# A change to a kernel

A Trainium2 kernel in raw Bass. Each change is traced through the code before it is run; then its result is given, and at the end why.

## The inputs

From the reference program:

~~~python
kernel_name = 'mk_decoder_preln_d1_seqx_r4_f9e012'
~~~

The reference program's inputs, by name, type and shape:

~~~text
x: float32 [1, 2048, 256]
ctx_1024: float32 [1, 1601, 256]
mask_BxSxS2_bf1: bool [1, 2048, 1601]
L0_attn_Wq: float32 [256, 256]
L0_attn_bq: float32 [256]
L0_attn_Wv: float32 [256, 256]
L0_attn_bv: float32 [256]
L0_attn_anomaly_matrix: float32 [256, 256]
L0_xattn_Wq: float32 [256, 256]
L0_xattn_Wkv: float32 [256, 512]
L0_xattn_Wo: float32 [256, 256]
L0_ffn_W1: float32 [4, 256, 1024]
L0_ffn_b1: float32 [4, 1024]
L0_ffn_W2: float32 [4, 1024, 256]
L0_ffn_b2: float32 [4, 256]
L0_ffn_Wg: float32 [256, 4]
L0_ffn_bg: float32 [4]
~~~

## The kernel

This version passes the check below. Parts that the changes do not touch are left out, as marked.

~~~python
from contextlib import ExitStack
import numpy as np
import concourse.bass as bass
from concourse import mybir
ALU = mybir.AluOpType
ACT = mybir.ActivationFunctionType
AX = mybir.AxisListType
F32 = mybir.dt.float32
F32R = mybir.dt.float32r
F16 = mybir.dt.float16
BF16 = mybir.dt.bfloat16
U8 = mybir.dt.uint8
I32 = mybir.dt.int32
U32 = mybir.dt.uint32
P = 128
N = 2048
D = 256
C = D // P
T = N // P
M = 1601
H = 4
HD = D // H
KB = 402
MP = 4 * KB
MC = -(-M // P)
MLAST = M - (MC - 1) * P
NB = N // 512
E = 4
DF = 1024
FC = DF // P
EPS = 1e-5
PAD_BIAS = -3.38e38
MAX_CAP = 3.0e38
MASKED = 3.4e38
REGION = N + P
SPARE = E * REGION
REC = D + 4
BLOCKS = T + E - 1
XROWS = SPARE + E * P
V_TOP = 4096.0
SELF_TOP = 16384.0
P_TOP = 16384.0
XHALF = 2 * 512
RING = 4
NOBODY = 65536.0
WE = 2 * C * DF
NG = -(-MC // 4)
XG = [range(4 * g, min(4 * g + 4, MC)) for g in range(NG)]
BANKS = {("x", 2, 2): 0, ("x", 2, 3): 1, ("xn",): 2, ("x", 3, 0): 0, ("xq",): 2, ("qs",): 2,
# ... lines 50 to 53 left out
def stage_of(use):
    if use[0] in ("s", "sum"):
        return 0
    if use[0] in ("xn", "xq", "qs") or (use[0] == "x" and (use[1] < 2 or use[1:] in ((2, 0), (2, 1)))):
        return 1
    return 2
def build(nc, io):
    with ExitStack() as ctx:
        emit(nc, io, ctx)
def emit(nc, io, ctx):
    def sb(name, shape, dt, on=None):
        return (on or ctx).enter_context(nc.sbuf_tensor(name, shape, dt))
    def sem(name):
        return ctx.enter_context(nc.semaphore(name))
    u_dram = nc.dram_tensor("u_dram", [T, P, 2 * C, P], F32, kind="Internal").ap()
    rows_dram = nc.dram_tensor("rows_dram", [XROWS, REC], F32, kind="Internal").ap()
    w1_dram = nc.dram_tensor("w1_dram", [2, T, P, 512], F32, kind="Internal").ap()
    w2_dram = nc.dram_tensor("w2_dram", [2, T, P, 512], F32, kind="Internal").ap()
    scores = ctx.enter_context(nc.psum_tensor("scores", [P, 4, 512], F32))
    flip = ctx.enter_context(nc.psum_tensor("flip", [P, 3, 512], F32))
    self_out = flip[:, 2, :]
    cross_out = ctx.enter_context(nc.psum_tensor("cross_out", [P, 512], F32))
# ... lines 76 to 119 left out
    vals_self = sb("vals_self", [P, T, 2, D], F16, keep)
    exp_self = sb("exp_self", [P, N], F32, keep)
    ps_self = sb("ps_self", [P, 4, 2, 512], F16, keep)
    constants_set = sem("constants_set")
    x_rows_loaded = [sem(f"x_rows_loaded{g}") for g in range(4)]
    biases_loaded = sem("biases_loaded")
    pro = ExitStack()
    w_raw = sb("w_raw", [P, 3, C, D], F32, pro)
    w_self = sb("w_self", [P, 3, 2, C, D], F32R, pro)
    x_all = sb("x_all", [P, T, D], F32, pro)
    mixed = sb("mixed", [P, 2, 2, C, D], F32R, pro)
    mixed_bias = sb("mixed_bias", [P, 2, C], F32, pro)
    u_out = sb("u_out", [P, 4, 2 * C, P], F32R, pro)
    v_tmp = sb("v_tmp", [P, 2, D], F32, pro)
    v_bound = sb("v_bound", [P, 6], F32, pro)
    bound16 = sb("bound16", [P, 1], BF16, pro)
    stats_pro = sb("stats_pro", [P, T, 6], F32, pro)
    mv_pro = sb("mv_pro", [P, T, 2], F32, pro)
    var_eps = sb("var_eps", [P, T], F32, pro)
    rstd_pro = sb("rstd_pro", [P, T], F32, pro)
    std_pro = sb("std_pro", [P, T], F32, pro)
    norm_eps = sb("norm_eps", [P, T], F32, pro)
    norm_inv = sb("norm_inv", [P, T], F32, pro)
    row_scale = sb("row_scale", [P, T], F32, pro)
    bq_col = sb("bq_col", [P, C], F32, pro)
    bv_row = sb("bv_row", [P, D], F32, pro)
    pro.close()
    keys_cross = sb("keys_cross", [P, 2, H, MP], F32R, keep)
    vals_cross = sb("vals_cross", [P, MC, H, 2, HD], F16, keep)
    pro2 = ExitStack()
    w2_raw = sb("w2_raw", [P, 4, C, D], F32, pro2)
    wk_dup = sb("wk_dup", [P, 2, C, H, 2, HD], F32R, pro2)
    wv_cross = sb("wv_cross", [P, 2, C, D], F32R, pro2)
    ctx_raw = sb("ctx_raw", [P, C, KB], F32, pro2)
    ctx_t = sb("ctx_t", [P, 2, C, MP], F32R, pro2)
    v_f32 = sb("v_f32", [P, MC, D], F32, pro2)
    v_max = sb("v_max", [P, 2, 4], F32, pro2)
    v_top = sb("v_top", [P, 2], F32, pro2)
    pro2.close()
    loop = ExitStack()
    u_tile = sb("u_tile", [P, 2 * C, P], F32R, loop)
    x_tile = sb("x_tile", [P, D], F32, loop)
    w_piece = sb("w_piece", [P, 2, 512], F32R, loop)
    w_high = sb("w_high", [P, 2, 512], F32R, loop)
    mask_tile = sb("mask_tile", [P, M], U8, loop)
    mask_bias = sb("mask_bias", [P, MP], BF16, loop)
# ... lines 166 to 211 left out
    pro_flipped = sem("pro_flipped")
    pro_xt_hi = sem("pro_xt_hi")
    pro_xt_lo = sem("pro_xt_lo")
    wq_flipped = sem("wq_flipped")
    mixed_ready = sem("mixed_ready")
    mixed_hi = sem("mixed_hi")
    mixed_lo = sem("mixed_lo")
    bias_mixed = sem("bias_mixed")
    mixed_bias_set = sem("mixed_bias_set")
    pro_u_ready = sem("pro_u_ready")
    u_hi_ready = sem("u_hi_ready")
    u_lo_ready = sem("u_lo_ready")
    u_stored = sem("u_stored")
    pro_v_ready = sem("pro_v_ready")
    pro_v_biased = sem("pro_v_biased")
    pro_v_hi = sem("pro_v_hi")
    bound_step = sem("bound_step")
    bound_summed = sem("bound_summed")
    bound_rooted = sem("bound_rooted")
    self_scale_step = sem("self_scale_step")
    pro_v_lo = sem("pro_v_lo")
    prologue_done = sem("prologue_done")
    cross_w_loaded = sem("cross_w_loaded")
    cross_w_hi = sem("cross_w_hi")
    cross_w_lo = sem("cross_w_lo")
    ctx_loaded = sem("ctx_loaded")
    ctx_hi = sem("ctx_hi")
    ctx_lo = sem("ctx_lo")
    cross_k_ready = sem("cross_k_ready")
    cross_k_hi = sem("cross_k_hi")
    cross_k_lo = sem("cross_k_lo")
    cross_v_ready = sem("cross_v_ready")
    cross_v_copied = sem("cross_v_copied")
    v_max_part = sem("v_max_part")
    v_top_ready = sem("v_top_ready")
    norm_step = sem("norm_step")
    v_pool_step = sem("v_pool_step")
    v_scale_step = sem("v_scale_step")
# ... lines 250 to 349 left out
    def bank(use):
        return BANKS[use]
    GROUPS = N // 512
    def value_chunks(n):
        return range(MC * n // (2 * H), MC * (n + 1) // (2 * H))
    block = ctx.enter_context(nc.Block())
    CONSTANTS = 15
    MIDDLE = 5
    def run_pipeline(eng, body, tiles=1):
        for j in (0, 1, 2):
            body(j, j)
        with eng.Fori(3, T - tiles, tiles) as j:
            for n in range(tiles):
                body(j + n, MIDDLE)
        for j in (T - 1, T, T + 1):
            body(j, j)
    def run_blocks(eng, body):
        for b in range(RING + 1):
            body(b, b)
        with eng.Fori(RING + 1, BLOCKS - 1 - RING, RING) as b:
            for n in range(RING):
                body(b + n, RING + 1 + n)
        for b in (BLOCKS - 2, BLOCKS - 1, BLOCKS):
            body(b, b)
    @block.sync
    def _(sp):
# ... lines 376 to 381 left out
        sp.dma_start(bq_col[:, :], io["bq"].rearrange("(c p) -> p c", p=P), allow_slow_non_contiguous=True).then_inc(biases_loaded, 16)
        sp.dma_start(bv_row[:, :], bass.AP(io["bv"].tensor, 0, [[0, P], [1, D]])).then_inc(biases_loaded, 16)
        sp.dma_start(bg_row[:, :], bass.AP(io["bg"].tensor, 0, [[0, P], [1, E]])).then_inc(biases_loaded, 16)
        sp.dma_start(wg[:, :, :], io["Wg"].rearrange("(c p) e -> p c e", p=P)).then_inc(biases_loaded, 16)
        wkv = io["Wkv"].rearrange("(c p) n -> p c n", p=P)
        sp.dma_start(w2_raw[:, 0, :, :], wkv[:, :, 0:D]).then_inc(cross_w_loaded, 16)
        sp.dma_start(w2_raw[:, 1, :, :], wkv[:, :, D:2 * D]).then_inc(cross_w_loaded, 16)
        sp.dma_start(w2_raw[:, 2, :, :], io["xWq"].rearrange("(c p) n -> p c n", p=P)).then_inc(cross_w_loaded, 16)
        sp.dma_start(w2_raw[:, 3, :, :], io["Wo"].rearrange("(c p) n -> p c n", p=P)).then_inc(cross_w_loaded, 16)
        def store_u(g):
            sp.wait_ge(u_lo_ready, C * (g + 1))
            sp.wait_ge(u_hi_ready, C * (g + 1))
            sp.dma_start(u_dram[4 * g:4 * g + 4].rearrange("t p c s -> p t c s"), u_out[:, :, :, :].bitcast(F32)).then_inc(u_stored, 16)
        ctx_v = io["ctxT"].rearrange("(c p) m -> p c m", p=P)
        for g in range(GROUPS):
            lo, hi = g * KB, min((g + 1) * KB, M)
            if g:
                sp.wait_ge(ctx_lo, g)
            sp.dma_start(ctx_raw[:, :, 0:hi - lo], ctx_v[:, :, lo:hi]).then_inc(ctx_loaded, 16)
            if g:
                store_u(g - 1)
        store_u(GROUPS - 1)
        sp.wait_ge(u_stored, 16 * GROUPS)
        sp.wait_ge(cross_w_lo, 4)
        def loads_a(t):
            sp.dma_start(u_tile[:, :, :].bitcast(F32), u_dram[bass.ds(t, 1), :, :, :].rearrange("a p c s -> p (a c) s")).then_inc(u_loaded, 16)
        def loads_x(t):
            sp.dma_start(x_tile[:, :], io["x"][bass.ds(t * P, P), :]).then_inc(x_loaded, 16)
        def loads_m(t):
            sp.dma_start(mask_tile[:, :], io["mask"][bass.ds(t * P, P), :]).then_inc(mask_loaded, 16)
        w1_pieces = io["W1"].rearrange("e (q r) (s f) -> (e q) (r s) f", q=4, s=2)
        w2_pieces = io["W2"].rearrange("e (q r p) d -> (e q) p r d", q=4, p=P)
        def load_piece(t):
            sp.dma_start(w_piece[:, 0, :].bitcast(F32), w1_pieces[bass.ds(t, 1), :, :].rearrange("a p f -> p (a f)")).then_inc(piece_loaded, 16)
            sp.dma_start(w_piece[:, 1, :].bitcast(F32).rearrange("p (r d) -> p r d", r=2),
                         w2_pieces[bass.ds(t, 1), :, :, :].rearrange("a p r d -> p (a r) d")).then_inc(piece_loaded, 16)
        def keep_piece(t):
            for part, held in ((0, w_high), (1, w_piece)):
                sp.dma_start(w1_dram[part, bass.ds(t, 1), :, :].rearrange("a p f -> p (a f)"), held[:, 0, :].bitcast(F32)).then_inc(piece_kept, 16)
                sp.dma_start(w2_dram[part, bass.ds(t, 1), :, :].rearrange("a p f -> p (a f)"), held[:, 1, :].bitcast(F32)).then_inc(piece_kept, 16)
        regions = rows_dram[0:SPARE, :].rearrange("(e b p) c -> b p e c", e=E, p=P)
        def first_pads():
            sp.dma_start(regions[0, :, :, :], pads[:, :].unsqueeze(1).broadcast_to([P, E, REC])).then_inc(pads_out, 16)
        def pad_block(t):
            sp.wait_ge(pads_out, 16 * t)
            sp.dma_start(regions[bass.ds(t, 1), :, :, :].rearrange("a p e c -> p (a e) c"),
                         pads[:, :].unsqueeze(1).broadcast_to([P, E, REC])).then_inc(pads_out, 16)
# ... lines 429 to 459 left out
        def load_w1(e):
            whole = w1s[:, e * WE:(e + 1) * WE].bitcast(F32).rearrange("p (two c f) -> p two c f", two=2, c=C)
            for part in range(2):
                sp.dma_start(whole[:, part, :, :], w1_parts[part, e, :, :, :].rearrange("c p f -> p c f")).then_inc(w1_loaded, 16)
        def load_w2(e):
            whole = w2s[:, e * WE:(e + 1) * WE].bitcast(F32).rearrange("p (two q f) -> p two q f", two=2, q=4)
            for part in range(2):
                sp.dma_start(whole[:, part, :, :], w2_parts[part, e, :, :, :].rearrange("q p f -> p q f")).then_inc(w2_loaded, 16)
# ... lines 468 to 484 left out
        def load_rows(b, k):
            if k >= 1:
                sp.wait_ge(rows_loaded, 16 * b)
            row = sp.value_load(table[0:1, 0, bass.ds(b, 1)], min_val=0, max_val=XROWS - P)
            sp.dma_start(rows[:, k % RING, :], rows_dram[bass.ds(row, P), :]).then_inc(rows_loaded, 16)
        for b in range(2):
            load_rows(b, b)
        def blocks(b, k):
            if k < BLOCKS - 2:
                if k >= 2:
                    sp.wait_ge(f_base, b - 1)
                    sp.wait_ge(f_who, b - 1)
                load_rows(b + 2, k + 2)
# ... lines 498 to 500 left out
    def _(pool):
# ... lines 502 to 529 left out
        for g in range(4):
            if g == 2:
                pool.wait_ge(bound_step, 3)
                pool.tensor_tensor(v_bound[:, 2:3], v_bound[:, 1:2], plus_half[:, 0:1], ALU.pow).then_inc(bound_rooted, 1)
            cols = slice(4 * g, 4 * g + 4)
            pool.wait_ge(pro_var_ready, g + 1)
            pool.tensor_tensor(rstd_pro[:, cols], var_eps[:, cols], minus_half[:, cols], ALU.pow).then_inc(pro_powers, 1)
            pool.tensor_tensor(std_pro[:, cols], mv_pro[:, cols, 1], plus_half[:, cols], ALU.pow).then_inc(pro_powers, 1)
        pool.wait_ge(v_max_part, 4)
        pool.partition_all_reduce(v_max[:, 1, :], v_max[:, 0, :], P, bass.bass_isa.ReduceOp.max).then_inc(v_pool_step, 1)
# ... lines 540 to 593 left out
            def norm(b, k):
                pool.wait_ge(f_eps, b + 1)
                pool.tensor_tensor(rs_f[:, 1:2], rs_f[:, 0:1], minus_half[:, 0:1], ALU.pow).then_inc(f_rstd, 1)
                if k >= RING:
                    pool.wait_ge(f_stored, 16 * (b - RING + 1))
                pool.wait_ge(rows_loaded, 16 * (b + 1))
                pool.tensor_copy(who[:, k % RING, :], rows[:, k % RING, D:D + 1]).wait_op(constants_set, CONSTANTS, "sem-ge").then_inc(f_who, 1)
# ... lines 601 to 616 left out
    def _(pe):
        def three(out, lhs, rhs, first=True, last=True):
            n = 0
            for c in range(C):
                for a, b in ((0, 0), (0, 1), (1, 0)):
                    mm = pe.matmul(out, lhs(a, c), rhs(b, c), start=(n == 0 and first), stop=(n == 3 * C - 1 and last))
                    n += 1
            return mm
        def self_u(g):
            for o in range(C):
                if g == 0:
                    pe.wait_ge(mixed_lo, 2)
                    pe.wait_ge(bound_step, 3)
                    pe.wait_ge(mixed_bias_set, 2)
                pe.wait_ge(pro_xt_lo, C * (g + 1))
                if g:
                    pe.wait_ge(u_lo_ready, C * (g - 1) + o + 1)
                out = self_out if o == 0 else cross_out
                three(out[:, :], lambda a, c: mixed[:, 1, a, c, o * P:(o + 1) * P],
                      lambda b, c: keys_self[:, b, c, g * 512:(g + 1) * 512]).then_inc(pro_u_ready, 1)
        pe.wait_ge(constants_set, CONSTANTS)
        def flip_x_pro(g):
            for c in range(C):
                if g:
                    pe.wait_ge(rows_scaled, 4 * (g + 1))
                    pe.wait_ge(pro_xt_lo, C * (g - 1) + c + 1)
                for n in range(4):
                    if g == 0:
                        pe.wait_ge(rows_scaled, n + 1)
                    tr = pe.transpose(flip[:, c, n * P:(n + 1) * P], x_all[:, 4 * g + n, c * P:(c + 1) * P], ident[:, :])
                tr.then_inc(pro_flipped, 1)
# ... lines 648 to 658 left out
        def self_v(g):
            for n in range(4):
                if g == 0:
                    pe.wait_ge(self_w_lo, 3)
                pe.wait_ge(pro_xt_lo, C * (g + 1))
                if g and n % 2 == 0:
                    pe.wait_ge(pro_v_biased, 4 * (g - 1) + n + 2)
                three(scores[:, 2 + n // 2, (n % 2) * D:(n % 2 + 1) * D],
                      lambda a, c: keys_self[:, a, c, (4 * g + n) * P:(4 * g + n + 1) * P],
                      lambda b, c: w_self[:, 1, b, c, :]).then_inc(pro_v_ready, 1)
# ... lines 669 to 685 left out
        for o in range(C):
            n = 0
            for c in range(C):
                for part in range(2):
                    mm = pe.matmul(cross_out[:, 16 + o:17 + o], w_self[:, 0, part, c, o * P:(o + 1) * P].bitcast(F32),
                                   mixed_bias[:, 0, c:c + 1], start=(n == 0), stop=(n == 3))
                    n += 1
        mm.then_inc(bias_mixed, 1)
# ... lines 694 to 699 left out
        for m in range(MC):
            rows = P if m < MC - 1 else MLAST
            if m == 0:
                pe.wait_ge(cross_w_lo, 2)
            pe.wait_ge(ctx_lo, (m * P + rows - 1) // KB + 1)
            if m >= 2:
                pe.wait_ge(cross_v_copied, m - 1)
            three(flip[0:rows, m % 2, 0:D], lambda a, c: ctx_t[:, a, c, m * P:m * P + rows],
                  lambda b, c: wv_cross[:, b, c, :]).then_inc(cross_v_ready, 1)
        for g in range(4):
            for h in range(H):
# ... lines 711 to 714 left out
                else:
                    pe.wait_ge(pro_v_biased, 4 * GROUPS)
                three(scores[:, h, 0:KB], lambda a, c: wk_dup[:, a, c, h, :, :],
                      lambda b, c: ctx_t[:, b, c, g * KB:(g + 1) * KB]).then_inc(cross_k_ready, 1)
        pe.wait_ge(cross_k_lo, 4 * H)
        def self_scores(j, k, n):
            if n == 0:
                pe.wait_ge(u_loaded, 16 * (j + 1))
            if k >= 2:
                pe.wait_ge(cross_max_half if n < 2 else cross_max_ready, 4 * (j - 1))
            elif k == 1:
                pe.wait_ge(self_exp, 1 + n // 2)
            three(scores[:, n, :], lambda a, c: u_tile[:, a * C + c, :],
                  lambda b, c: keys_self[:, b, c, n * 512:(n + 1) * 512]).then_inc(scores_ready, 1)
        def self_flip(j, k, g):
            use = ("s", g)
            if g % 2 == 0:
                pe.wait_ge(self_exp, 2 * j + g // 2 + 1)
            for n in range(4):
                m = 4 * g + n
                tr = pe.transpose(flip[:, bank(use), n * P:(n + 1) * P], exp_self[:, m * P:(m + 1) * P], ident[:, :])
            tr.then_inc(self_flipped, 1)
        def self_values(j, k, g):
            pe.wait_ge(self_p_lo, 4 * j + g + 1)
            for n in range(4):
                m = 4 * g + n
                for a, b in ((0, 0), (0, 1), (1, 0)):
                    mm = pe.matmul(self_out[:, 0:D], ps_self[:, g, a, n * P:(n + 1) * P], vals_self[:, m, b, :],
                                   start=(m == 0 and a == 0 and b == 0), stop=(m == T - 1 and a == 1))
            mm.then_inc(self_p_used, 1)
        def cross_scores(j, k, h, half):
            if h == 0 and half == 0:
                pe.wait_ge(qt_ready, j)
            if h == 0 and k < T:
                pe.wait_ge(self_exp, 2 * j + half + 1)
            if h > 0 or k >= T:
                pe.wait_ge(cross_max_ready if half else cross_max_half, 4 * (j - 1) + h)
            for n in (2 * half, 2 * half + 1):
                for part in range(2):
                    mm = pe.matmul(scores[:, n, 0:KB], qt[:, h, :], keys_cross[:, part, h, n * KB:(n + 1) * KB],
                                   start=(part == 0), stop=(part == 1))
            mm.then_inc(cross_scores_ready, 1)
        def cross_flip(j, k, h, g):
            use = ("x", h, g)
            t = j - stage_of(use)
            if g % 2 == 0:
                pe.wait_ge(cross_exp_ready, 8 * t + 2 * h + g // 2 + 1)
            for n, m in enumerate(XG[g]):
                rows = P if m < MC - 1 else MLAST
                tr = pe.transpose(flip[0:rows, bank(use), n * P:(n + 1) * P], exp_cross[:, h % 2, m * P:m * P + rows], ident[:, :])
            tr.then_inc(cross_flipped, 1)
        def cross_values(j, k, h, g):
            t = j - (2 if (h, g) in ((2, 0), (2, 1)) else stage_of(("x", h, g)))
            pe.wait_ge(cross_p_lo, 16 * t + 4 * h + g + 1)
            if h == 0 and g == 0 and k >= 2:
                pe.wait_ge(o_summed, t)
            for n, m in enumerate(XG[g]):
                rows = P if m < MC - 1 else MLAST
                pe.matmul(cross_out[:, h * P:(h + 1) * P], ps_cross[0:rows, g, 0, n * P:(n + 1) * P],
                          vals_cross[0:rows, m, h, :, :], start=(m == 0), stop=False, skip_group_check=True)
                mm = pe.matmul(cross_out[:, h * P:h * P + HD], ps_cross[0:rows, g, 1, n * P:(n + 1) * P],
                               vals_cross[0:rows, m, h, 0, :], start=False, stop=(m == MC - 1), skip_group_check=True)
            mm.then_inc(cross_p_used, 1)
        def small(use, j, k, ready, value, filled, work):
            pe.wait_ge(ready, value)
            work(flip[:, bank(use), :]).then_inc(filled, 1)
        def flip_row(src):
            def work(out):
                for c in range(C):
                    tr = pe.transpose(out[:, c * P:(c + 1) * P], src[:, c * P:(c + 1) * P], ident[:, :])
                return tr
            return work
        def flip_queries(out):
            for h in range(H):
                tr = pe.transpose(out[:, h * P:(h + 1) * P], qs[:, h, :, :].bitcast(F32), ident[:, :])
            return tr
        def gate(out):
            for c in range(C):
                mm = pe.matmul(out[:, 0:E], x3t[:, c, :], wg[:, c, :], start=(c == 0), stop=(c == C - 1))
            return mm
        def rank(out):
            pe.matmul(out[:, 0:E], below[:, :], onehot16[:, :], start=True, stop=True)
            return pe.matmul(out[:, E:2 * E], ones[:, :], onehot16[:, :], start=True, stop=True)
# ... lines 798 to 956 left out
        def warm(count):
            for n in range(count):
                pe.transpose(scores[:, 3, 0:P], ident[:, :], ident[:, :])
# ... lines 960 to 962 left out
        def flip_x(b, k):
            pe.wait_ge(f_xn, b + 1)
            for c in range(C):
                tr = pe.transpose(self_out[:, c * P:(c + 1) * P], xn_f[:, c * P:(c + 1) * P], ident[:, :])
            tr.then_inc(f_x_flipped, 1)
# ... lines 968 to 1002 left out
    @block.scalar
    def _(act):
        def copy(out, in_, **kw):
            return act.activation(out, in_, ACT.Copy, **kw)
        act.wait_ge(self_w_loaded, 16 * 3)
        copy(w_self[:, 2, 0, :, :], w_raw[:, 2, :, :]).then_inc(self_w_hi, 1)
        act.wait_ge(wq_flipped, 1)
        copy(w_self[:, 0, 0, :, :], scores[:, 0, :].rearrange("p (c n) -> p c n", c=C)).then_inc(self_w_hi, 1)
        copy(w_self[:, 1, 0, :, :], w_raw[:, 1, :, :]).then_inc(self_w_hi, 1)
        def u_hi(g):
            for o in range(C):
                act.wait_ge(pro_u_ready, C * g + o + 1)
                if g:
                    act.wait_ge(u_stored, 16 * g)
                out = self_out if o == 0 else cross_out
                act.wait_ge(mixed_bias_set, 2)
                act.activation(u_out[:, :, o, :], out[:, :].rearrange("p (t s) -> p t s", t=4), ACT.Identity,
                               bias=mixed_bias[:, 1, o:o + 1]).then_inc(u_hi_ready, 1)
        def xt_hi_pro(g):
            for c in range(C):
                act.wait_ge(pro_flipped, C * g + c + 1)
                copy(keys_self[:, 0, c, g * 512:(g + 1) * 512], flip[:, c, :]).then_inc(pro_xt_hi, 1)
        xt_hi_pro(0)
        act.wait_ge(mixed_ready, 1)
        copy(mixed[:, 0, 0, :, :], scores[:, 1, :].rearrange("p (c n) -> p c n", c=C)).then_inc(mixed_hi, 1)
        act.wait_ge(mixed_ready, 2)
        copy(mixed[:, 1, 0, :, :], scores[:, 0, :].rearrange("p (c n) -> p c n", c=C), scale=1.0 / 16.0).then_inc(mixed_hi, 1)
        for g in range(GROUPS):
            if g < GROUPS - 1:
                xt_hi_pro(g + 1)
            for n in range(4):
                act.wait_ge(pro_v_biased, 4 * g + n + 1)
                act.wait_ge(self_scale_step, 2)
                act.activation(vals_self[:, 4 * g + n, 0, :], v_tmp[:, n % 2, :], ACT.Copy,
                               scale=self_scale[:, 0:1]).then_inc(pro_v_hi, 1)
            u_hi(g)
            if g == 0:
                act.wait_ge(cross_w_loaded, 64)
                for dup in range(2):
                    copy(wk_dup[:, 0, :, :, dup, :], w2_raw[:, 0, :, :].rearrange("p c (h d) -> p c h d", h=H)).then_inc(cross_w_hi, 1)
                for n, w in ((1, wv_cross), (2, wq_cross), (3, wo_cross)):
                    copy(w[:, 0, :, :], w2_raw[:, n, :, :]).then_inc(cross_w_hi, 1)
            act.wait_ge(ctx_loaded, 16 * (g + 1))
            act.wait_ge(v_scale_step, 1)
            copy(ctx_t[:, 0, :, g * KB:min((g + 1) * KB, M)], ctx_raw[:, :, 0:min(KB, M - g * KB)]).then_inc(ctx_hi, 1)
        for m in range(MC):
            rows = P if m < MC - 1 else MLAST
            act.wait_ge(cross_v_ready, m + 1)
            act.wait_ge(v_pool_step, 1)
            copy(v_f32[0:rows, m, :], flip[0:rows, m % 2, 0:D]).then_inc(cross_v_copied, 1)
        act.wait_ge(u_stored, 16 * GROUPS)
        act.wait_ge(u_lo_ready, C * GROUPS)
        act.wait_ge(pro_v_lo, 4 * GROUPS)
        for g in range(4):
            for h in range(H):
                act.wait_ge(cross_k_ready, H * g + h + 1)
                copy(keys_cross[:, 0, h, g * KB:(g + 1) * KB], scores[:, h, 0:KB]).then_inc(cross_k_hi, 1)
                if g >= 2:
                    for m in value_chunks(H * (g - 2) + h):
                        act.wait_ge(v_scale_step, 4)
                        act.activation(vals_cross[:, m, :, 0, :], v_f32[:, m, :].rearrange("p (h d) -> p h d", h=H), ACT.Copy,
                                       scale=v_scale[:, 0:1]).then_inc(cross_v_hi, 1)
        copy(barrier[:, 0:1], ident[:, 0:1]).then_inc(prologue_done, 1)
        act.wait_ge(prologue_done, 3)
        def piece_high(j):
            act.wait_ge(piece_loaded, 32 * (j + 1))
            copy(w_high[:, :, :], w_piece[:, :, :].bitcast(F32)).then_inc(piece_hi, 1)
        def cross_hi(j, k, h, g):
            use = ("x", h, g)
            t = j - stage_of(use)
            act.wait_ge(cross_flipped, 16 * t + 4 * h + g + 1)
            if h + g + k > 3 + 0:
                pass
            w = len(XG[g]) * P
            rows = P if g < NG - 1 else MLAST
            if not (k == 1 and h == 0):
                act.wait_ge(cross_p_used, 16 * t + 4 * h + g - 3)
            copy(ps_cross[0:rows, g, 0, 0:w], flip[0:rows, bank(use), 0:w]).then_inc(cross_p_hi, 1)
        def self_hi(j, k, g):
            act.wait_ge(self_flipped, 4 * j + g + 1)
            if k >= 1:
                act.wait_ge(self_p_used, 4 * j + g - 3)
            copy(ps_self[:, g, 0, :], flip[:, bank(("s", g)), :], scale=P_TOP).then_inc(self_p_hi, 1)
        def body(j, k):
            a, b, c = k < T, 1 <= k <= T, k >= 2
            if c:
                cross_hi(j, k, 2, 2)
            if b:
                act.wait_ge(xn_flipped, j)
                copy(xt[:, 0, :, :], flip[:, bank(("xn",)), 0:D].rearrange("p (c s) -> p c s", c=C)).then_inc(xt_hi, 1)
            if c:
                cross_hi(j, k, 2, 3)
            if a:
                piece_high(j)
            if b:
                act.wait_ge(q_ready, j)
                if k >= 2:
                    act.wait_ge(q_flipped, j - 1)
                copy(qs[:, :, 0, :], flip[:, bank(("xq",)), 0:D].rearrange("p (h d) -> p h d", h=H)).then_inc(qs_hi, 1)
            if c:
                cross_hi(j, k, 3, 0)
# ... lines 1104 to 1128 left out
            if c:
                act.wait_ge(o_flipped, j - 1)
                copy(ot[:, 0, :, :], flip[:, bank(("o",)), 0:D].rearrange("p (c s) -> p c s", c=C)).then_inc(ot_hi, 1)
            if b:
                cross_hi(j, k, 0, 0)
# ... lines 1134 to 1142 left out
            if c:
                act.wait_ge(x3_flipped, j - 1)
                if k > 2:
                    act.wait_ge(gate_ready, j - 2)
                copy(x3t[:, :, :], flip[:, bank(("x3",)), 0:D].rearrange("p (c s) -> p c s", c=C)).then_inc(x3t_ready, 1)
            if b:
                cross_hi(j, k, 1, 2)
# ... lines 1150 to 1157 left out
        def self_exps(j, k, half):
            if half == 0:
                act.wait_ge(self_max, j + 1)
                if k >= 1:
                    act.wait_ge(self_p_used, 4 * j)
                    act.wait_ge(x1_ready, j)
            banks = slice(half * NB // 2, (half + 1) * NB // 2)
            act.activation(exp_self[:, half * N // 2:(half + 1) * N // 2].rearrange("p (n s) -> p n s", n=NB // 2),
                           scores[:, banks, :], ACT.Exp, bias=sneg[:, 0:1],
                           accum_out=sden[:, half:half + 1]).then_inc(self_exp, 1)
        def cross_exp(j, k, h, half):
            if half == 0:
                act.wait_ge(cross_max_ready, 4 * (j - 1) + h + 1)
                if h == 0 and k >= 2:
                    act.wait_ge(o_step, 3 * (j - 1))
            cols = slice(XHALF, MP) if half else slice(0, XHALF)
            act.activation(exp_cross[:, h % 2, cols], exp_cross[:, h % 2, cols], ACT.Exp, bias=xneg[:, h % 2, 1:2],
                           scale=-1.0, accum_out=xden[:, half, h:h + 1]).then_inc(cross_exp_ready, 1)
        run_pipeline(act, body, 2)
        copy(barrier[:, 0:1], ident[:, 0:1]).then_inc(attention_done, 1)
        act.wait_ge(attention_done, 3)
        def blocks(b, k):
            def x_hi_f(b):
                act.wait_ge(f_x_flipped, b + 1)
                copy(xt_f[:, 0, :, :], self_out[:, 0:D].rearrange("p (c s) -> p c s", c=C)).then_inc(f_xt_hi, 1)
            def gelu(b, n):
                act.wait_ge(f_bias, 2 * b + n + 1)
                cols = slice(n * 512, (n + 1) * 512)
                act.activation(hidden[:, cols], hidden[:, cols], ACT.Gelu).then_inc(f_gelu, 1)
            if k == 0:
                x_hi_f(0)
            if k >= 1:
                for n in range(2):
                    act.wait_ge(f_h_flipped, 2 * (b - 1) + n + 1)
                    if k >= 2:
                        act.wait_ge(f_y, b - 1)
                    copy(ht[:, 0, 4 * n:4 * n + 4, :], flip[:, n, :].rearrange("p (c s) -> p c s", c=4)).then_inc(f_ht_hi, 1)
            if k < BLOCKS:
                gelu(b, 0)
# ... lines 1197 to 1202 left out
    def _(dve):
        def low(out, full, hi):
            return dve.tensor_tensor(out, full, hi, ALU.subtract)
        def statistics_pro(g):
            tiles = range(4 * g, 4 * g + 4)
            dve.wait_ge(x_rows_loaded[g], 16)
            for t in tiles:
                dve.bn_stats(stats_pro[:, t, :], x_all[:, t, :]).then_inc(pro_stats, 1)
            dve.wait_ge(pro_stats, 8 * g + 4)
            for t in tiles:
                dve.bn_aggr(mv_pro[:, t, :], stats_pro[:, t, :]).then_inc(pro_stats, 1)
            dve.wait_ge(pro_stats, 8 * g + 8)
            dve.tensor_scalar(var_eps[:, 4 * g:4 * g + 4], mv_pro[:, 4 * g:4 * g + 4, 1], EPS, None, ALU.add).then_inc(pro_var_ready, 1)
        def scale_rows(g):
            cols = slice(4 * g, 4 * g + 4)
            dve.wait_ge(pro_powers, 2 * g + 2)
            dve.scalar_tensor_tensor(out=norms[:, cols], in0=rstd_pro[:, cols], scalar=float(D) ** 0.5, in1=std_pro[:, cols],
                                     op0=ALU.mult, op1=ALU.mult).then_inc(norm_step, 1)
            dve.wait_ge(norm_step, 4 * g + 1)
            dve.tensor_scalar(norm_eps[:, cols], norms[:, cols], 1e-9, None, ALU.add).then_inc(norm_step, 1)
            dve.wait_ge(norm_step, 4 * g + 2)
            dve.reciprocal(norm_inv[:, cols], norm_eps[:, cols]).then_inc(norm_step, 1)
            dve.wait_ge(norm_step, 4 * g + 3)
            dve.tensor_tensor(row_scale[:, cols], norm_inv[:, cols], rstd_pro[:, cols], ALU.mult).then_inc(norm_step, 1)
            dve.wait_ge(norm_step, 4 * g + 4)
            for t in range(4 * g, 4 * g + 4):
                dve.tensor_scalar(x_all[:, t, :], x_all[:, t, :], mv_pro[:, t, 0:1], row_scale[:, t:t + 1],
                                  ALU.subtract, ALU.mult).then_inc(rows_scaled, 1)
        def xt_lo_pro(g):
            for c in range(C):
                dve.wait_ge(pro_xt_hi, C * g + c + 1)
                low(keys_self[:, 1, c, g * 512:(g + 1) * 512], flip[:, c, :],
                    keys_self[:, 0, c, g * 512:(g + 1) * 512].bitcast(F32)).then_inc(pro_xt_lo, 1)
        def u_lo(g):
            for o in range(C):
                dve.wait_ge(u_hi_ready, C * g + o + 1)
                out = self_out if o == 0 else cross_out
                dve.scalar_tensor_tensor(out=u_out[:, :, C + o, :], in0=out[:, :].rearrange("p (t s) -> p t s", t=4),
                                         scalar=mixed_bias[:, 1, o:o + 1], in1=u_out[:, :, o, :].bitcast(F32), op0=ALU.add,
                                         op1=ALU.subtract).then_inc(u_lo_ready, 1)
        dve.memset(ctx_t[:, :, :, M:MP].bitcast(F32), 0.0).then_inc(v_scale_step, 1)
        statistics_pro(0)
        statistics_pro(1)
        scale_rows(0)
        dve.wait_ge(self_w_hi, 1)
        low(w_self[:, 2, 1, :, :], w_raw[:, 2, :, :], w_self[:, 2, 0, :, :].bitcast(F32)).then_inc(self_w_lo, 1)
        dve.wait_ge(self_w_hi, 2)
        low(w_self[:, 0, 1, :, :], scores[:, 0, :].rearrange("p (c n) -> p c n", c=C),
            w_self[:, 0, 0, :, :].bitcast(F32)).then_inc(self_w_lo, 1)
        xt_lo_pro(0)
        dve.wait_ge(self_w_hi, 3)
        low(w_self[:, 1, 1, :, :], w_raw[:, 1, :, :], w_self[:, 1, 0, :, :].bitcast(F32)).then_inc(self_w_lo, 1)
        dve.wait_ge(mixed_hi, 1)
        low(mixed[:, 0, 1, :, :], scores[:, 1, :].rearrange("p (c n) -> p c n", c=C),
            mixed[:, 0, 0, :, :].bitcast(F32)).then_inc(mixed_lo, 1)
        dve.tensor_tensor_reduce(v_tmp[:, :, :].rearrange("p c n -> p (c n)"), w_raw[:, 1, :, :].rearrange("p c n -> p (c n)"),
# ... lines 1259 to 1266 left out
        dve.wait_ge(bias_mixed, 1)
        dve.tensor_copy(mixed_bias[:, 0, :], cross_out[:, 8:8 + C]).then_inc(mixed_bias_set, 1)
        dve.wait_ge(bound_summed, 1)
        dve.tensor_copy(v_bound[:, 1:2], cross_out[:, 0:1]).then_inc(bound_step, 1)
        dve.wait_ge(bias_mixed, 2)
        dve.tensor_scalar(mixed_bias[:, 1, :], cross_out[:, 16:16 + C], 1.0 / 16.0, None, ALU.mult).then_inc(mixed_bias_set, 1)
        dve.wait_ge(biases_loaded, 64)
        for g in range(GROUPS):
            if g < GROUPS - 1:
                xt_lo_pro(g + 1)
            if g < GROUPS - 2:
                statistics_pro(g + 2)
            if g == 0:
# ... lines 1280 to 1289 left out
            for n in range(4):
# ... lines 1291 to 1296 left out
                if n % 2:
                    for m in (n - 1, n):
                        dve.wait_ge(pro_v_hi, 4 * g + m + 1)
                        dve.wait_ge(pro_v_biased, 4 * g + m + 1)
                        dve.scalar_tensor_tensor(out=vals_self[:, 4 * g + m, 1, :], in0=v_tmp[:, m % 2, :], scalar=self_scale[:, 0:1],
                                                 in1=vals_self[:, 4 * g + m, 0, :], op0=ALU.mult,
                                                 op1=ALU.subtract).then_inc(pro_v_lo, 1)
            if g < GROUPS - 2:
                scale_rows(g + 2)
            u_lo(g)
            if g == 0:
                for dup in range(2):
                    dve.wait_ge(cross_w_hi, dup + 1)
                    for c in range(C):
                        op = low(wk_dup[:, 1, c, :, dup, :], w2_raw[:, 0, c, :].rearrange("p (h d) -> p h d", h=H),
                                 wk_dup[:, 0, c, :, dup, :].bitcast(F32))
                    if dup:
                        op.then_inc(cross_w_lo, 1)
            if g == 1:
                for n, w in ((1, wv_cross), (2, wq_cross), (3, wo_cross)):
                    dve.wait_ge(cross_w_hi, 2 + n)
                    low(w[:, 1, :, :], w2_raw[:, n, :, :], w[:, 0, :, :].bitcast(F32)).then_inc(cross_w_lo, 1)
            dve.wait_ge(ctx_hi, g + 1)
            cols = slice(g * KB, min((g + 1) * KB, M))
            low(ctx_t[:, 1, :, cols], ctx_raw[:, :, 0:min(KB, M - g * KB)], ctx_t[:, 0, :, cols].bitcast(F32)).then_inc(ctx_lo, 1)
        dve.wait_ge(u_stored, 16 * GROUPS)
        for g in range(4):
            for h in range(H):
                if g == 0:
                    dve.wait_ge(cross_v_copied, MC)
                    dve.tensor_reduce(v_max[:, 0, h:h + 1], v_f32[:, MC * h // H:MC * (h + 1) // H, :], AX.XY, ALU.max,
                                      apply_absolute_value=True).then_inc(v_max_part, 1)
                dve.wait_ge(cross_k_hi, H * g + h + 1)
                cols = slice(g * KB, (g + 1) * KB)
                low(keys_cross[:, 1, h, cols], scores[:, h, 0:KB], keys_cross[:, 0, h, cols].bitcast(F32)).then_inc(cross_k_lo, 1)
                if g == 1 and h == H - 1:
                    dve.wait_ge(v_pool_step, 2)
                    dve.tensor_reduce(v_top[:, 0:1], v_max[:, 1, :], AX.X, ALU.max).then_inc(v_top_ready, 1)
# ... lines 1335 to 1353 left out
        def cross_lo(j, k, h, g):
            use = ("x", h, g)
            t = j - stage_of(use)
            w = len(XG[g]) * P
            rows = P if g < NG - 1 else MLAST
            dve.wait_ge(cross_p_hi, 16 * t + 4 * h + g + 1)
            low(ps_cross[0:rows, g, 1, 0:w], flip[0:rows, bank(use), 0:w], ps_cross[0:rows, g, 0, 0:w]).then_inc(cross_p_lo, 1)
        def self_lo(j, k, g):
            dve.wait_ge(self_p_hi, 4 * j + g + 1)
            dve.scalar_tensor_tensor(out=ps_self[:, g, 1, :], in0=flip[:, bank(("s", g)), :], scalar=P_TOP,
                                     in1=ps_self[:, g, 0, :], op0=ALU.mult, op1=ALU.subtract).then_inc(self_p_lo, 1)
        def part_max(j, k, n):
            dve.wait_ge(scores_ready, 4 * j + n + 1)
            dve.tensor_reduce(smax[:, n:n + 1], scores[:, n, :], AX.X, ALU.max).then_inc(max_part, 1)
        def cross_max(j, k, h, half):
# ... lines 1369 to 1374 left out
            else:
                dve.wait_ge(cross_max_half, 4 * (j - 1) + h + 1)
            cols = slice(2 * half * KB, 2 * (half + 1) * KB)
            dve.tensor_tensor_reduce(exp_cross[:, h % 2, cols].rearrange("p (n s) -> p n s", n=2),
                                     scores[:, 2 * half:2 * half + 2, 0:KB],
                                     mask_bias[:, cols].rearrange("p (n s) -> p n s", n=2), -1.0,
                                     xneg[:, h % 2, 0:1] if half else MAX_CAP, ALU.add, ALU.min,
                                     xneg[:, h % 2, half:half + 1]).wait_op(constants_set, CONSTANTS, "sem-ge").then_inc(cross_max_ready if half else cross_max_half, 1)
        def body(j, k):
# ... lines 1384 to 1388 left out
            if b:
                dve.wait_ge(xt_hi, j)
                low(xt[:, 1, :, :], flip[:, bank(("xn",)), 0:D].rearrange("p (c s) -> p c s", c=C),
                    xt[:, 0, :, :].bitcast(F32)).then_inc(xt_lo, 1)
            if a:
# ... lines 1394 to 1397 left out
            if b:
                dve.wait_ge(qs_hi, j)
                low(qs[:, :, 1, :], flip[:, bank(("xq",)), 0:D].rearrange("p (h d) -> p h d", h=H),
                    qs[:, :, 0, :].bitcast(F32)).then_inc(qs_lo, 1)
            if a:
# ... lines 1403 to 1440 left out
            if c:
                dve.wait_ge(ot_hi, j - 1)
                low(ot[:, 1, :, :], flip[:, bank(("o",)), 0:D].rearrange("p (c s) -> p c s", c=C),
                    ot[:, 0, :, :].bitcast(F32)).then_inc(ot_lo, 1)
            if a:
# ... lines 1446 to 1521 left out
            def after(n):
                dve.wait_ge(gate_step, 6 * (j - 2) + n)
# ... lines 1524 to 1545 left out
        def ranks(j, k):
            dve.wait_ge(rank_ready, j - 1)
            dve.tensor_tensor(rank_e[:, :], flip[:, bank(("rank",)), 0:E], seen[:, :], ALU.add).then_inc(rank_added, 1)
            dve.wait_ge(rank_added, j - 1)
            dve.tensor_tensor(seen[:, :], flip[:, bank(("rank",)), E:2 * E], seen[:, :], ALU.add).then_inc(rank_used, 1)
        def destination(j, k):
            dve.tensor_tensor_reduce(gsc[:, 5, :], rank_e[:, :], onehot[:, :], 1.0, 0.0, ALU.mult, ALU.add,
                                     dest[:, 0:1]).then_inc(dest_step, 1)
            dve.wait_ge(dest_step, j - 1)
            if k > 2:
                dve.wait_ge(routed, 16 * (j - 2))
            dve.tensor_copy(dest_i[:, :], dest[:, :]).then_inc(dest_ready, 1)
# ... lines 1558 to 1560 left out
        def step(op):
            steps[0] += 1
            op.then_inc(table_step, 1)
            dve.wait_ge(table_step, steps[0])
# ... lines 1565 to 1580 left out
        for n, width in ((1, DF), (2, D), (3, WE)):
            step(dve.tensor_scalar(tab[:, 3 + n, :], tab[:, 0, :], float(E - 1), float(width), ALU.min, ALU.mult))
            dve.tensor_copy(table[:, n, :], tab[:, 3 + n, :]).then_inc(table_ready, 1)
        dve.wait_ge(table_ready, 4)
# ... lines 1585 to 1599 left out
        def normalise(b, k):
            dve.wait_ge(f_rstd, b + 1)
            if k >= 1:
                dve.wait_ge(f_x_flipped, b)
            dve.tensor_scalar(xn_f[:, :], rows[:, k % RING, 0:D], mv_f[:, 0:1], rs_f[:, 1:2], ALU.subtract,
                              ALU.mult).then_inc(f_xn, 1)
        def blocks(b, k):
            def x_lo_f(b):
                dve.wait_ge(f_xt_hi, b + 1)
                low(xt_f[:, 1, :, :], self_out[:, 0:D].rearrange("p (c s) -> p c s", c=C),
                    xt_f[:, 0, :, :].bitcast(F32)).then_inc(f_xt_lo, 1)
# ... lines 1611 to 1647 left out
def kernel(**inputs):
# ... lines 1649 to 1652 left out
    def array(name):
        return _np.asarray(inputs[name])
# ... lines 1655 to 1675 left out
    for name, a in laid_out.items():
        arrays[name] = _np.ascontiguousarray(a)
        io[name] = nc.dram_tensor(name, arrays[name].shape, _mybir.dt.from_np(arrays[name].dtype), kind="ExternalInput").ap()
    io["out"] = nc.dram_tensor("out", (N, D), F32, kind="ExternalOutput").ap()
# ... lines 1680 to 1683 left out
~~~

## The check

Each version is built for the chip and then run in the instruction-level simulator with its race detector on. The run must end, and the outputs must be finite and agree with the reference within bounds. A version can fail by a data race, a semaphore race, a deadlock, NaN or inf, wrong values, a read of memory that it has not written, or a refusal by the build. The simulator fills memory that was never written with NaN and refuses most reads of bytes that still belong to an earlier tile. The race detector takes semaphore waits and drains, with what follows from them, as order. Queue order serves between TensorE's matmuls and transposes, except in the row-tile case below; on another engine it does not order a compute instruction's write after an earlier compute instruction's read, whatever the distance. It also counts as data races, when nothing orders them, two engines on one PSUM bank and 32-partition quadrant, reads included; two matmuls from different row tiles of one tiling mode into one bank and quadrant; and two Pool instructions in which different Q7 cores both read or both write the same 16 partitions, the cores being counted from each operand's start partition. A wait on an engine's compute instruction covers its earlier compute instructions. Most reads of SBUF or PSUM bytes last written under another tensor's name are refused, padding included.

## Change 1, to the kernel above

~~~diff
--- before.py
+++ after.py
@@ -129,7 +129,7 @@
     x_all = sb("x_all", [P, T, D], F32, pro)
     mixed = sb("mixed", [P, 2, 2, C, D], F32R, pro)
     mixed_bias = sb("mixed_bias", [P, 2, C], F32, pro)
-    u_out = sb("u_out", [P, 4, 2 * C, P], F32R, pro)
+    u_out = sb("u_out", [P, 2, 4, 2 * C, P], F32R, pro)
     v_tmp = sb("v_tmp", [P, 2, D], F32, pro)
     v_bound = sb("v_bound", [P, 6], F32, pro)
     bound16 = sb("bound16", [P, 1], BF16, pro)
@@ -150,7 +150,7 @@
     w2_raw = sb("w2_raw", [P, 4, C, D], F32, pro2)
     wk_dup = sb("wk_dup", [P, 2, C, H, 2, HD], F32R, pro2)
     wv_cross = sb("wv_cross", [P, 2, C, D], F32R, pro2)
-    ctx_raw = sb("ctx_raw", [P, C, KB], F32, pro2)
+    ctx_raw = sb("ctx_raw", [P, 3, C, KB], F32, pro2)
     ctx_t = sb("ctx_t", [P, 2, C, MP], F32R, pro2)
     v_f32 = sb("v_f32", [P, MC, D], F32, pro2)
     v_max = sb("v_max", [P, 2, 4], F32, pro2)
@@ -391,16 +391,16 @@
         def store_u(g):
             sp.wait_ge(u_lo_ready, C * (g + 1))
             sp.wait_ge(u_hi_ready, C * (g + 1))
-            sp.dma_start(u_dram[4 * g:4 * g + 4].rearrange("t p c s -> p t c s"), u_out[:, :, :, :].bitcast(F32)).then_inc(u_stored, 16)
+            sp.dma_start(u_dram[4 * g:4 * g + 4].rearrange("t p c s -> p t c s"), u_out[:, g % 2, :, :, :].bitcast(F32)).then_inc(u_stored, 16)
         ctx_v = io["ctxT"].rearrange("(c p) m -> p c m", p=P)
         for g in range(GROUPS):
             lo, hi = g * KB, min((g + 1) * KB, M)
-            if g:
-                sp.wait_ge(ctx_lo, g)
-            sp.dma_start(ctx_raw[:, :, 0:hi - lo], ctx_v[:, :, lo:hi]).then_inc(ctx_loaded, 16)
-            if g:
-                store_u(g - 1)
-        store_u(GROUPS - 1)
+            if g == 3:
+                store_u(0)
+                sp.wait_ge(ctx_lo, 1)
+            sp.dma_start(ctx_raw[:, g % 3, :, 0:hi - lo], ctx_v[:, :, lo:hi]).then_inc(ctx_loaded, 16)
+        for g in range(1, GROUPS):
+            store_u(g)
         sp.wait_ge(u_stored, 16 * GROUPS)
         sp.wait_ge(cross_w_lo, 4)
         def loads_a(t):
@@ -1012,11 +1012,11 @@
         def u_hi(g):
             for o in range(C):
                 act.wait_ge(pro_u_ready, C * g + o + 1)
-                if g:
-                    act.wait_ge(u_stored, 16 * g)
+                if g >= 2:
+                    act.wait_ge(u_stored, 16 * (g - 1))
                 out = self_out if o == 0 else cross_out
                 act.wait_ge(mixed_bias_set, 2)
-                act.activation(u_out[:, :, o, :], out[:, :].rearrange("p (t s) -> p t s", t=4), ACT.Identity,
+                act.activation(u_out[:, g % 2, :, o, :], out[:, :].rearrange("p (t s) -> p t s", t=4), ACT.Identity,
                                bias=mixed_bias[:, 1, o:o + 1]).then_inc(u_hi_ready, 1)
         def xt_hi_pro(g):
             for c in range(C):
@@ -1044,7 +1044,7 @@
                     copy(w[:, 0, :, :], w2_raw[:, n, :, :]).then_inc(cross_w_hi, 1)
             act.wait_ge(ctx_loaded, 16 * (g + 1))
             act.wait_ge(v_scale_step, 1)
-            copy(ctx_t[:, 0, :, g * KB:min((g + 1) * KB, M)], ctx_raw[:, :, 0:min(KB, M - g * KB)]).then_inc(ctx_hi, 1)
+            copy(ctx_t[:, 0, :, g * KB:min((g + 1) * KB, M)], ctx_raw[:, g % 3, :, 0:min(KB, M - g * KB)]).then_inc(ctx_hi, 1)
         for m in range(MC):
             rows = P if m < MC - 1 else MLAST
             act.wait_ge(cross_v_ready, m + 1)
@@ -1237,8 +1237,8 @@
             for o in range(C):
                 dve.wait_ge(u_hi_ready, C * g + o + 1)
                 out = self_out if o == 0 else cross_out
-                dve.scalar_tensor_tensor(out=u_out[:, :, C + o, :], in0=out[:, :].rearrange("p (t s) -> p t s", t=4),
-                                         scalar=mixed_bias[:, 1, o:o + 1], in1=u_out[:, :, o, :].bitcast(F32), op0=ALU.add,
+                dve.scalar_tensor_tensor(out=u_out[:, g % 2, :, C + o, :], in0=out[:, :].rearrange("p (t s) -> p t s", t=4),
+                                         scalar=mixed_bias[:, 1, o:o + 1], in1=u_out[:, g % 2, :, o, :].bitcast(F32), op0=ALU.add,
                                          op1=ALU.subtract).then_inc(u_lo_ready, 1)
         dve.memset(ctx_t[:, :, :, M:MP].bitcast(F32), 0.0).then_inc(v_scale_step, 1)
         statistics_pro(0)
@@ -1318,7 +1318,7 @@
                     low(w[:, 1, :, :], w2_raw[:, n, :, :], w[:, 0, :, :].bitcast(F32)).then_inc(cross_w_lo, 1)
             dve.wait_ge(ctx_hi, g + 1)
             cols = slice(g * KB, min((g + 1) * KB, M))
-            low(ctx_t[:, 1, :, cols], ctx_raw[:, :, 0:min(KB, M - g * KB)], ctx_t[:, 0, :, cols].bitcast(F32)).then_inc(ctx_lo, 1)
+            low(ctx_t[:, 1, :, cols], ctx_raw[:, g % 3, :, 0:min(KB, M - g * KB)], ctx_t[:, 0, :, cols].bitcast(F32)).then_inc(ctx_lo, 1)
         dve.wait_ge(u_stored, 16 * GROUPS)
         for g in range(4):
             for h in range(H):
~~~

### Trace

1. The diff in order, with C=2, GROUPS=4, KB=402, M=1601.
 - `u_out` becomes `[P, 2, 4, 2 * C, P]`: 8192 to 16384 bytes per partition.
 - `ctx_raw` becomes `[P, 3, C, KB]`: 3216 to 9648 bytes.
 - `store_u` reads `u_out[:, g % 2]` and increments `u_stored`.
 - The sync loop loads `ctx_raw[:, g % 3]`, increments `ctx_loaded`, and before g=3 only runs `store_u(0)` and `wait_ge(ctx_lo, 1)`. Stores 1 to 3 follow the loop.
 - `u_hi` waits on `u_stored` from g=2, for 16*(g-1), and writes slot g % 2.
 - The scalar copy and the vector `low` read slot g % 3 of `ctx_raw`; `u_lo` uses slot g % 2 of `u_out`.

2. Shapes of the new slices. `u_out[:, g % 2, :, o, :]` is [P, 4, P], matching `out` rearranged as "p (t s)". `u_out[:, g % 2, :, :, :]` is [P, 4, 4, P], as the old store was. `ctx_raw[:, g % 3, :, 0:hi - lo]` is [P, 2, 402], and [P, 2, 395] for g=3 (1601 - 1206), the same width as the reader's `min(KB, M - g * KB)`. Every slice lies inside its tensor, and each index is a Python integer. Engines and memories of the operands are as before.

3. Does the larger `u_out` reach bytes that another tensor uses too early? `pro` closes before `keys_cross` (2*4*1608*4 = 51456) and `vals_cross` (13*4*2*64*2 = 13312) are made, so the two can lie over it, 64768 bytes in all. Ahead of `u_out` stand 6144 + 12288 + 16384 + 8192 + 16 = 43024. `u_out` now ends near 59408, `v_tmp` near 61456, and the rest of `pro` adds about 2 KB, to about 63.4 KB. That still ends below 64768, so the tensors of `pro2` remain clear of it. The tail of `u_out` would now lie under `vals_cross`. Its writer on ACT first executes `act.wait_ge(u_stored, 16 * GROUPS)`, `act.wait_ge(u_lo_ready, C * GROUPS)` and `act.wait_ge(pro_v_lo, 4 * GROUPS)`. With all four stores issued, 64 means all have landed, so those waits close the overlay.

4. Space: `pro2` grows by 6432 bytes. The full list of kept and loop tensors is left out, so no total can be formed. Nothing printed shows an overflow.

5. Does the new order of the sync queue hang? `store_u(0)` needs `u_lo_ready` 2 and `u_hi_ready` 2. `u_hi(0)` has no wait on `u_stored`, and the loads of groups 0 to 2 do not depend on the store. `ctx_lo` 1 comes from the vector engine at g=0, after `ctx_hi` 1, which needs `ctx_loaded` 16 from load 0. Load 3 then goes out. `u_hi(2)` needs 16, for which store 0 is already issued ahead of load 3. `u_hi(3)` needs 32: store 1 is issued after `u_lo(1)`, and `u_lo(1)` does not need load 3. PE's `self_u(g)` waits are untouched. Each wait can be met; there is no cycle.

6. Is the reuse of slot 0 by load 3 ordered? ACT reads group 0 before `ctx_hi` 1; DVE waits `ctx_hi` 1, reads it, and increments `ctx_lo` to 1; sync waits `ctx_lo` 1 before load 3. Both readers are covered by that chain. Slots 1 and 2 are filled once each.

7. Does `ctx_loaded` still tell which load landed? Before the change, load g was issued only after `wait_ge(ctx_lo, g)`. `ctx_lo` g follows `ctx_hi` g, which follows `act.wait_ge(ctx_loaded, 16 * g)`, so one load at most was outstanding. Now the trips run as follows:
 - g=0: load into slot 0, issued at once.
 - g=1: load into slot 1, no wait.
 - g=2: load into slot 2, no wait.
 - g=3: after `store_u(0)` and `ctx_lo` 1.
 
 Three DMAs can thus be in flight on one semaphore, each giving +16 in parts as its engines finish.

8. Follow the first consumer: at g=0 ACT executes `act.wait_ge(ctx_loaded, 16 * (g + 1))`, that is 16. The Trainium skill, on DMA semaphores and why they count by 16, says two DMAs in flight sharing a semaphore let the later one's early engine completions fill the count before the earlier has fully landed, and gives one semaphore per in-flight slot as the rule. For example, load 0 at 12 and load 1 at 4 make 16 with part of slot 0 not landed. The same page states that completion is not FIFO per issuing engine, so issue order on the sync queue gives no help.

9. Could another line keep loads 0 and 1 apart? Between them the printed loop has no wait: the only guard is `if g == 3`. ACT's other waits before its copy (`u_hi(0)`, `cross_w_loaded` 64 and `v_scale_step` 1 among them) concern other data, and 64 on `cross_w_loaded` covers four earlier DMAs, not load 0. The wait for 16 can be met by increments of loads 0, 1 and 2 in any mix. Likewise the wait for 32 at g=1 can be met with load 2's increments. The suspicion stands as a failure.

10. The same question for `u_stored`. Store 1 waits only for `u_lo_ready` 4 and `u_hi_ready` 4. `u_hi(1)` no longer waits on store 0, so store 0 can still be in flight when store 1 is issued. `act.wait_ge(u_stored, 16)` at `u_hi(2)` can then be met partly by store 1, and slot 0 overwritten while store 0 reads it. At g=3 the wait for 32 guards slot 1. `u_hi(2)` had itself waited only for 16, so store 2 can be issued while stores 0 and 1 are unfinished, and its increments can help make 32. This is a second case of the same kind.

11. Contrast inside the code: `load_rows` waits `rows_loaded` 16*b before each further DMA, and `x_rows_loaded` has one semaphore per group. Other shared semaphores such as `cross_w_loaded` are waited for as a full total on ACT. The altered loads have neither form of protection.

12. Weighing. Shapes, overlay, slot reuse and progress close; the space total remains open. The unordered increments of loads 0, 1 and 2 against the wait for 16 are present on every schedule by construction, since no line orders them, and they precede the `u_stored` case. The resulting unordered read of `ctx_raw` would also be a data race, but its root is a wait that different increments can meet, which should be reported as a semaphore race. Numeric damage would depend on timing. The forecast is a failure by semaphore race on `ctx_loaded`.

Verdict before the run: it fails with a semaphore race (chance of passing: 4 in 100).

### Result

The version failed with a semaphore race.

~~~text
SemaphoreRace: Activation (I-6377) waits for semaphore $138 ctx_loaded >= 16, which can be met by SP (I-67) (incremented it to 16) and also by SP (I-69) (incremented it to 48): on hardware the wait may pass after either.
~~~

## Trying a fix

Steps 7 to 9 hold: SP I-67 and I-69 are unordered loads behind Activation I-6377's wait for 16 on `ctx_loaded`. Each load needs its predecessor's full count first, as `load_rows` does, without new semaphores. Step 10 finds the same slip on `u_stored`; `store_u` needs the same wait.

~~~diff
--- before.py
+++ after.py
@@ -390,4 +390,6 @@
         sp.dma_start(w2_raw[:, 3, :, :], io["Wo"].rearrange("(c p) n -> p c n", p=P)).then_inc(cross_w_loaded, 16)
         def store_u(g):
+            if g:
+                sp.wait_ge(u_stored, 16 * g)
             sp.wait_ge(u_lo_ready, C * (g + 1))
             sp.wait_ge(u_hi_ready, C * (g + 1))
@@ -399,4 +401,6 @@
                 store_u(0)
                 sp.wait_ge(ctx_lo, 1)
+            if g:
+                sp.wait_ge(ctx_loaded, 16 * g)
             sp.dma_start(ctx_raw[:, g % 3, :, 0:hi - lo], ctx_v[:, :, lo:hi]).then_inc(ctx_loaded, 16)
         for g in range(1, GROUPS):
~~~

Every later increment of `ctx_loaded` or `u_stored` now follows the full count of the earlier DMAs, so the waits for 16, 32 and 48 are unambiguous. Both sets of slots stay, and loads 1 and 2 still run ahead of their readers. The new waits need only DMAs already issued, so no cycle forms. The larger tensors' space and the shifted overlay with left-out loop tensors remain the risk, a modest one. Chance of passing: 90 in 100.

The patched version passed the check.

The pass confirms that the two waits order the increments well enough for the simulator; the patched version was not run on a chip. The patch cures the fault but adds more order than needed. While the loads share one semaphore, each needs its predecessor's full count first; one semaphore per load would make those waits needless. That `store_u` needs the same wait is too strong for its last call: store 3 waits for `u_hi_ready` 8, which follows ACT's wait for 32 in `u_hi(3)`, so no printed wait for a partial total needs the new wait for 48. Given up is the overlap of loads with each other, and of stores with each other. The `u_stored` hunk was not tested alone.

## Why change 1 failed

The Trainium skill's DMA page says that parts of a later DMA can fill the count of an earlier one in flight on the same semaphore, and asks for one semaphore per in-flight slot. On one semaphore, a later DMA is safe for a wait that does not count it if it is ordered after that wait, or after the increments that the wait counts. In the passing kernel `sp.wait_ge(ctx_lo, g)` stood before every load after the first, which put load g after ACT's wait for 16*g.

A chip is exposed too: the page reports stale data observed on trn2 with a shared semaphore. This kernel was not run on a chip.

The trace in hindsight. The forecast of a failure was right, and steps 7 to 9 decided it. Recounted: 3216 to 9648 bytes for `ctx_raw`, 43024 ahead of `u_out`, 64768 for the overlay.

Step 4's open space total is settled, since the patched version builds with the same shapes. Step 3 rests partly on unprinted DVE lines that fill `vals_cross`; the patched version's pass bears the overlay out in the simulator.

Step 10's `u_stored` case is not in the failing run's message, which names only `ctx_loaded`. In the patched version store g is issued only after `u_stored` has reached 16*g, so the waits of `u_hi(2)` for 16 and `u_hi(3)` for 32 each cover whole stores.

To carry over. When a buffer is deepened and the wait between its DMA loads or stores is dropped, check whether several DMAs now increment one semaphore while a consumer waits for a partial total; each one in flight needs its own semaphore, or a later one must be ordered after the consumer's wait or after the full count of the earlier ones that the wait counts.
